# Gated cross-attention followed by a gated expert-choice mixture-of-experts feed-forward layer

A Trainium2 kernel in Tile, and a series of changes to it. Each change is traced through the code, then its result is given.

The first phase walks 64 batch elements in a software pipeline: `stage_a` normalizes and projects a group of four, `stacks` loads the split query and key rows, `stage_s` finds row maxima, `stage_p` forms the softmax and its weighted values, and `stage_r` normalizes again and scores the router. TensorE does the products in PSUM, ScalarE the exponentials and most copies, VectorE and GpSimd the arithmetic, and many float32 operands are split into two or three narrower parts so that the sums keep their precision. The second phase finds, per expert, the exact threshold for the top 1,024 tokens by a bitwise search and turns ranks into positions. The third phase gathers each expert's rows, runs the feed-forward layer and adds the scaled result into `out` by indirect DMA. Tile pools hand out slots by tag, and Tile orders the engines from the reads and writes of each tile.

## The inputs

The reference program's inputs, by name, type and shape:

~~~text
x: float32 [64, 128, 256]
ctx_1024: float32 [64, 128, 256]
mask_BxS2_ik0: int32 [64, 128]
g_xattn: float32 [1]
g_ffn: float32 [1]
L0_xattn_Wq: float32 [256, 256]
L0_xattn_bq: float32 [256]
L0_xattn_Wk: float32 [256, 256]
L0_xattn_bk: float32 [256]
L0_xattn_Wv: float32 [256, 256]
L0_xattn_bv: float32 [256]
L0_ffn_Wg: float32 [8, 256]
L0_ffn_W1: float32 [8, 512, 256]
L0_ffn_W2: float32 [8, 256, 512]
L0_ffn_W3: float32 [8, 512, 256]
~~~

## The kernel

This version passes the check below.

~~~python
import math
from contextlib import ExitStack
import concourse.bass as bass
import concourse.tile as tile
from concourse import bass_isa, mybir
from concourse._compat import with_exitstack
from concourse.masks import make_identity
F32 = mybir.dt.float32
F32R = mybir.dt.float32r
BF16 = mybir.dt.bfloat16
F16 = mybir.dt.float16
I32 = mybir.dt.int32
AF = mybir.ActivationFunctionType
ALU = mybir.AluOpType
AX = mybir.AxisListType
PSUM = bass.MemoryType.PSUM
DRAM = bass.MemoryType.DRAM
P = 128
B, S, D = 64, 128, 256
N = B * S
H, DH = 16, 16
E, HID = 8, 512
CAP = N // E
GB = 4
NG = B // GB
GT = GB * S
ROW = D + E
EPS = 1e-5
SCALE = 1.0 / math.sqrt(10.0)
FAR = 16384.0
@with_exitstack
def gated_xattn_moe_kernel(
    ctx: ExitStack,
    tc: tile.TileContext,
    x: bass.AP,
    ctxT: bass.AP,
    mask: bass.AP,
    g_xattn: bass.AP,
    g_ffn: bass.AP,
    wq: bass.AP,
    bq: bass.AP,
    wk: bass.AP,
    bk: bass.AP,
    wv: bass.AP,
    bv: bass.AP,
    wg: bass.AP,
    w1: bass.AP,
    w2: bass.AP,
    w3: bass.AP,
    consts: bass.AP,
    out: bass.AP,
):
    nc = tc.nc
    cp = ctx.enter_context(tc.tile_pool(name="const", bufs=1))
    dram = ctx.enter_context(tc.tile_pool(name="dram", bufs=1, space=DRAM))
    table = dram.tile([N, ROW], F32, name="table")
    ident = cp.tile([P, P], F32, name="ident")
    make_identity(nc, ident)
    tg = cp.tile([P, 2], F32, name="tg")
    ones = cp.tile([P, P], F32, name="ones")
    nc.vector.memset(ones, 1.0)
    ones_bf = cp.tile([P, P], BF16, name="ones_bf")
    nc.vector.memset(ones_bf, 1.0)
    before = cp.tile([P, P], F32, name="before")
    nc.gpsimd.memset(before, 1.0)
    nc.gpsimd.affine_select(
        out=before, in_=before, compare_op=ALU.is_gt, fill=0.0, base=0,
        pattern=[[1, P]], channel_multiplier=-1,
    )
    before_bf = cp.tile([P, P], BF16, name="before_bf")
    nc.vector.tensor_copy(before_bf, before)
    neg_half = cp.tile([P, GB], F32, name="neg_half")
    nc.vector.memset(neg_half, -0.5)
    scores = cp.tile([P, E, B], F32, name="scores")
    wts = {}
    def load_expert(e):
        w1_sb = wp.tile([P, 2, HID], F32, name="w1_sb", tag="w1")
        w3_sb = wp.tile([P, 2, HID], F32, name="w3_sb", tag="w3")
        w2_sb = wp.tile([P, HID // P, D], F32, name="w2_sb", tag="w2")
        nc.sync.dma_start(out=w1_sb, in_=w1[e])
        nc.sync.dma_start(out=w3_sb, in_=w3[e])
        nc.sync.dma_start(out=w2_sb, in_=w2[e])
        wts[e] = (w1_sb, w3_sb, w2_sb)
    def split_expert(e):
        pairs = []
        for i, t in enumerate(wts.pop(e)):
            h = wp.tile(list(t.shape), F32R, name=f"wh{i}", tag=f"wh{i}")
            l = wp.tile(list(t.shape), F32R, name=f"wl{i}", tag=f"wl{i}")
            for c in range(2):
                cs = slice(c * t.shape[1] // 2, (c + 1) * t.shape[1] // 2)
                nc.scalar.copy(h[:, cs], t[:, cs])
                nc.gpsimd.tensor_tensor(l[:, cs], t[:, cs], h[:, cs].bitcast(F32), ALU.subtract)
            pairs.append((h, l))
        return pairs
    with ExitStack() as ph1:
        def pool(name, bufs, **kw):
            return ph1.enter_context(tc.tile_pool(name=name, bufs=bufs, **kw))
        c1 = pool("const1", 1)
        xp = pool("xload", 3)
        lp = pool("load", 2)
        ps_mm = pool("ps_mm", 2, space=PSUM)
        ph0 = ExitStack()
        st0 = ph0.enter_context(tc.tile_pool(name="stage", bufs=1))
        cst = c1.tile([P, 4], F32, name="cst")
        nc.sync.dma_start(out=cst, in_=consts)
        gates = c1.tile([P, 2], F32, name="gates")
        nc.sync.dma_start(out=gates[:, 0:1], in_=g_xattn.to_broadcast([P, 1]))
        nc.sync.dma_start(out=gates[:, 1:2], in_=g_ffn.to_broadcast([P, 1]))
        x_ld, c_ld = {}, {}
        def load_group(g):
            x_g = xp.tile([P, GB, D], F32, name="x_g", tag="x_g")
            nc.sync.dma_start(
                out=x_g, in_=x[g * GT : (g + 1) * GT, :].rearrange("(t p) d -> p t d", p=P)
            )
            c_g = lp.tile([P, 2, GT], F32, name="c_g", tag="c_g")
            nc.sync.dma_start(out=c_g, in_=ctxT[g])
            x_ld[g], c_ld[g] = x_g, c_g
        load_group(0)
        raw = {}
        for nm, src in (("k", wk), ("q", wq), ("v", wv)):
            t = st0.tile([P, 2, D], F32, name=f"w{nm}_raw")
            nc.sync.dma_start(out=t, in_=src.rearrange("(c p) d -> p c d", p=P))
            raw[nm] = t
        braw = st0.tile([3, 3, D], F32, name="braw")
        for i, src in enumerate((bq, bk, bv)):
            nc.sync.dma_start(out=braw[:, i, :], in_=src.to_broadcast([3, D]))
        mi = st0.tile([B, S], I32, name="mi")
        nc.sync.dma_start(out=mi, in_=mask.rearrange("o (b s) -> (o b) s", s=S))
        mr = st0.tile([3 * NG, GT], I32, name="mr")
        for i in range(3):
            nc.sync.dma_start(
                out=mr[i * NG : (i + 1) * NG], in_=mask.rearrange("o (g k) -> (o g) k", k=GT)
            )
        wg_sb = c1.tile([P, 2, E], F32, name="wg_sb")
        nc.sync.dma_start(out=wg_sb, in_=wg)
        nc.scalar.activation(tg, gates, AF.Tanh)
        neg_id = c1.tile([P, P], BF16, name="neg_id")
        nc.vector.tensor_scalar(neg_id, ident, -1.0, None, ALU.mult)
        id_bf = c1.tile([P, P], BF16, name="id_bf")
        nc.vector.tensor_copy(id_bf, ident)
        ones_w = c1.tile([3, GT], BF16, name="ones_w")
        nc.vector.memset(ones_w, 1.0)
        wq_s = c1.tile([P, 2, D], F32, name="wq_s")
        nc.vector.tensor_scalar(
            wq_s.rearrange("p c (d h) -> p c d h", h=H),
            raw["q"].rearrange("p c (h d) -> p c d h", h=H), SCALE, None, ALU.mult,
        )
        wk_f = st0.tile([P, 2, D], F32, name="wk_f")
        nc.vector.tensor_copy(
            wk_f.rearrange("p c (d h) -> p c d h", h=H),
            raw["k"].rearrange("p c (h d) -> p c d h", h=H),
        )
        wv_f = st0.tile([P, 2, D], F32, name="wv_f")
        nc.vector.tensor_scalar(wv_f, raw["v"], tg[:, 0:1], None, ALU.mult)
        def two(t, nm):
            h = c1.tile([P, 2, D], F32R, name=f"{nm}_h")
            l = c1.tile([P, 2, D], F32R, name=f"{nm}_l")
            nc.vector.tensor_copy(h, t)
            nc.vector.tensor_tensor(l, t, h.bitcast(F32), ALU.subtract)
            return h, l
        wk_2 = two(wk_f, "wk")
        wv_2 = two(wv_f, "wv")
        bf = st0.tile([3, 3, D], F32, name="bf")
        for i in range(2):
            src = braw[:, i, :].rearrange("p (h d) -> p d h", h=H)
            dst = bf[:, i, :].rearrange("p (d h) -> p d h", h=H)
            nc.vector.tensor_scalar(dst, src, SCALE if i == 0 else 1.0, None, ALU.mult)
        nc.vector.tensor_scalar(bf[:, 2, :], braw[:, 2, :], tg[0:3, 0:1], None, ALU.mult)
        b_parts = c1.tile([3, 3, D], BF16, name="b_parts")
        bp = [st0.tile([3, 3, D], BF16, name=f"bp{i}") for i in range(3)]
        rest = st0.tile([3, 3, D], F32, name="rest")
        nc.vector.tensor_copy(bp[0], bf)
        nc.vector.tensor_tensor(rest, bf, bp[0], ALU.subtract)
        nc.vector.tensor_copy(bp[1], rest)
        nc.vector.tensor_tensor(bp[2], rest, bp[1], ALU.subtract)
        nc.vector.tensor_scalar(b_parts, bp[0], cst[0:3, 1:2], None, ALU.mult)
        for i in (1, 2):
            pick = st0.tile([3, 3, D], BF16, name=f"pick{i}")
            nc.vector.tensor_scalar(pick, bp[i], cst[0:3, 1 + i : 2 + i], None, ALU.mult)
            nc.vector.tensor_tensor(b_parts, b_parts, pick, ALU.add)
        mf = st0.tile([B, S], F32, name="mf")
        nc.vector.tensor_scalar(mf, mi, 0.0, None, ALU.not_equal)
        some = st0.tile([B, 1], F32, name="some")
        nc.vector.tensor_reduce(some, mf, AX.X, ALU.max)
        some_w = st0.tile([B, P], F32, name="some_w")
        nc.vector.tensor_copy(some_w, some.to_broadcast([B, P]))
        live_ps = ps_mm.tile([P, GT], F32, name="live_ps", tag="mm")
        nc.tensor.matmul(live_ps[:, :B], some_w, ident[:B, :B], start=True, stop=True)
        live = c1.tile([P, B], F32, name="live")
        nc.vector.tensor_copy(live, live_ps[:, :B])
        live_bf = c1.tile([3, B], BF16, name="live_bf")
        nc.vector.tensor_copy(live_bf, live[0:3, :])
        mb = st0.tile([3 * NG, GT], BF16, name="mb")
        nc.vector.tensor_scalar(mb, mr, 0.0, cst[: 3 * NG, 0:1], ALU.is_equal, ALU.mult)
        mb_d = dram.tile([3, N], BF16, name="mb_d")
        nc.sync.dma_start(out=mb_d.rearrange("t (g k) -> (t g) k", k=GT), in_=mb)
        ph0.close()
        kp = pool("stack", 1)
        qp1 = pool("parts", 1)
        ap1 = pool("projA", 1)
        vp = pool("vals", 3)
        pp = pool("post", 2)
        sp = pool("small", 4)
        hp = pool("head", 3)
        ps_s = pool("ps_s", 2, space=PSUM)
        ps_t = pool("ps_t", 2, space=PSUM)
        ps_o = pool("ps_o", 2, space=PSUM)
        HT2 = 2 * P
        NR, MR, XR = 96, 99, 102
        NST = 4
        qst = [kp.tile([P, H, HT2], BF16, name=f"qst{i}") for i in range(NST)]
        kst = [kp.tile([P, H, HT2], BF16, name=f"kst{i}") for i in range(NST)]
        for t in (x for pair in zip(qst, kst) for x in pair):
            nc.gpsimd.memset(t[NR:], 1.0)
        def layernorm(dst, src, keep=None):
            st = sp.tile([P, GB, 6], F32, name="st", tag="st")
            mv = sp.tile([P, GB, 2], F32, name="mv", tag="mv")
            for j in range(GB):
                nc.vector.bn_stats(st[:, j, :], src[:, j, :])
                nc.vector.bn_aggr(mv[:, j, :], st[:, j, :])
            nm = sp.tile([P, GB], F32, name="nm", tag="nm")
            nc.gpsimd.tensor_scalar(nm, mv[:, :, 0], -1.0, None, ALU.mult)
            ve = sp.tile([P, GB], F32, name="ve", tag="ve")
            nc.gpsimd.tensor_scalar(ve, mv[:, :, 1], EPS, None, ALU.add)
            rstd = sp.tile([P, GB], F32, name="rstd", tag="rstd")
            nc.gpsimd.tensor_tensor(rstd, ve, neg_half, ALU.pow)
            if keep is not None:
                nc.gpsimd.tensor_tensor(rstd, rstd, keep, ALU.mult)
            for j in range(GB):
                nc.gpsimd.tensor_scalar(
                    dst[:, j, :], src[:, j, :], nm[:, j : j + 1], rstd[:, j : j + 1],
                    ALU.add, ALU.mult,
                )
        def transpose_rows(dst, src, c):
            ps = ps_mm.tile([P, GT], F32, name="ps_tr", tag="mm")
            for j in range(GB):
                nc.tensor.transpose(
                    ps[:, j * P : (j + 1) * P], src[:, j, c * P : (c + 1) * P], ident
                )
            nc.scalar.copy(dst[:, c, :], ps)
        def three(ps, outs):
            for t in range(3):
                nc.scalar.copy(outs[t], ps)
                if t < 2:
                    nc.tensor.matmul(
                        ps, neg_id, outs[t], start=False, stop=True, skip_group_check=True
                    )
        vals, halves_q, halves_k, x1s = {}, {}, {}, {}
        def stage_a(g):
            box = {}
            def norm():
                if g + 1 < NG:
                    load_group(g + 1)
                xn = ap1.tile([P, GB, D], F32, name="xn", tag="xn")
                layernorm(xn, x_ld[g], live[:, g * GB : (g + 1) * GB])
                box["xn"] = xn
                ch = ap1.tile([P, 2, GT], F32R, name="ch", tag="ch")
                cl = ap1.tile([P, 2, GT], F32R, name="cl", tag="cl")
                c_g = c_ld.pop(g)
                for c in range(2):
                    nc.vector.tensor_copy(ch[:, c], c_g[:, c])
                    nc.gpsimd.tensor_tensor(
                        cl[:, c], c_g[:, c], ch[:, c].bitcast(F32), ALU.subtract
                    )
                box["c"] = ch, cl
                box["xnT"] = ap1.tile([P, 2, GT], F32, name="xnT", tag="xnT")
                box["q"] = qp1.tile([P, 3, 2, GT], BF16, name="q_parts", tag="q_parts")
                box["k"] = qp1.tile([P, 3, 2, GT], BF16, name="k_parts", tag="k_parts")
                box["qd"] = dram.tile([3, DH, H, GT], BF16, name=f"qd{g}")
                box["kd"] = dram.tile([3, DH, H, GT], BF16, name=f"kd{g}")
                va = vp.tile([P, GB, H, 50], BF16, name="va", tag="va")
                nc.gpsimd.memset(va[:, :, :, 48:49], 1.0)
                vals[g] = va
            def turn(c):
                transpose_rows(box["xnT"], box["xn"], c)
            def query(c):
                ps = ps_mm.tile([P, GT], F32, name="pq", tag="mm")
                cs = slice(c * P, (c + 1) * P)
                nc.tensor.matmul(
                    ps, b_parts[:, 0, cs],
                    live_bf[:, g * GB : (g + 1) * GB].unsqueeze(2).to_broadcast([3, GB, P]),
                    start=True, stop=False,
                )
                for cc in range(2):
                    nc.tensor.matmul(
                        ps, wq_s[:, cc, cs], box["xnT"][:, cc, :], start=False, stop=(cc == 1)
                    )
                three(ps, [box["q"][:, t, c, :] for t in range(3)])
            def key(c):
                ps = ps_mm.tile([P, GT], F32, name="pk", tag="mm")
                cs = slice(c * P, (c + 1) * P)
                ch, cl = box["c"]
                nc.tensor.matmul(ps, b_parts[:, 1, cs], ones_w, start=True, stop=False)
                n = 0
                for w, a in ((wk_2[0], ch), (wk_2[1], ch), (wk_2[0], cl)):
                    for cc in range(2):
                        nc.tensor.matmul(
                            ps, w[:, cc, cs], a[:, cc, :], start=False, stop=(n == 5)
                        )
                        n += 1
                three(ps, [box["k"][:, t, c, :] for t in range(3)])
            def value(jj):
                ps = ps_mm.tile([P, 2, D], F32, name="pv", tag="mm")
                ch, cl = box["c"]
                nc.tensor.matmul(
                    ps, ones_w[:, :P], b_parts[:, 2, :].unsqueeze(1).to_broadcast([3, 2, D]),
                    start=True, stop=False,
                )
                for i in range(2):
                    tok = slice((2 * jj + i) * P, (2 * jj + i + 1) * P)
                    n = 0
                    for a, w in ((ch, wv_2[0]), (cl, wv_2[0]), (ch, wv_2[1])):
                        for cc in range(2):
                            nc.tensor.matmul(
                                ps[:, i], a[:, cc, tok], w[:, cc, :],
                                start=False, stop=(i == 1 and n == 5),
                            )
                            n += 1
                va = vals[g]
                v4 = ps.rearrange("p j (h d) -> p j h d", d=DH)
                for t in range(3):
                    out_t = va[:, 2 * jj : 2 * jj + 2, :, t * DH : (t + 1) * DH]
                    nc.scalar.copy(out_t, v4)
                    if t < 2:
                        for i in range(2):
                            nc.tensor.matmul(
                                v4[:, i], neg_id, out_t[:, i], start=False, stop=True,
                                skip_group_check=True,
                            )
            def put(nm):
                for t in range(3):
                    nc.sync.dma_start(
                        out=box[nm + "d"][t].rearrange("(c d) h k -> (d h) c k", c=2),
                        in_=box[nm][:, t],
                    )
            return [
                norm, lambda: key(0), lambda: key(1), lambda: put("k"),
                lambda: turn(0), lambda: turn(1), lambda: query(0), lambda: query(1),
                lambda: put("q"), lambda: value(0), lambda: value(1),
            ], box
        def stacks(hf, box):
            g = hf // 2
            tok = slice((hf % 2) * HT2, (hf % 2 + 1) * HT2)
            q, k = qst[hf % NST], kst[hf % NST]
            r = 0
            for n in (3, 2, 1):
                nc.sync.dma_start(
                    out=k[r : r + DH * n], in_=box["kd"][0:n, :, :, tok],
                )
                nc.sync.dma_start(
                    out=q[r : r + DH * n],
                    in_=box["qd"][3 - n, :, :, tok].unsqueeze(0).to_broadcast([n, DH, H, HT2]),
                )
                r += DH * n
            nc.sync.dma_start(
                out=k[NR:MR],
                in_=mb_d[:, hf * HT2 : (hf + 1) * HT2].unsqueeze(1).to_broadcast([3, H, HT2]),
            )
            halves_q[hf], halves_k[hf] = q, k
        mx_of = {}
        def stage_s(b):
            hf, i2 = b // 2, b % 2
            tok = slice(i2 * P, (i2 + 1) * P)
            def bank(i):
                if i2 == 0 and i == 0:
                    mx_of[hf] = sp.tile([P, 2, H], F32, name="mx", tag="mx")
                q, k = halves_q[hf], halves_k[hf]
                sc = ps_s.tile([P, 4, P], F32, name="sc", tag="sc")
                for m in range(4):
                    h = 4 * i + m
                    nc.tensor.matmul(
                        sc[:, m, :], q[:MR, h, tok], k[:MR, h, tok], start=True, stop=True
                    )
                nc.vector.tensor_reduce(
                    mx_of[hf][:, i2, 4 * i : 4 * i + 4], sc, AX.X, ALU.max
                )
            def finish():
                mx = mx_of.pop(hf)
                nm = sp.tile([P, 2, 3, H], BF16, name="nmx", tag="nmx")
                neg = sp.tile([P, 2, H], F32, name="neg", tag="neg")
                nc.gpsimd.tensor_scalar(neg, mx, -1.0, None, ALU.mult)
                nc.gpsimd.tensor_scalar(nm[:, :, 0, :], mx, -1.0, None, ALU.mult)
                nc.gpsimd.tensor_tensor(neg, neg, nm[:, :, 0, :], ALU.subtract)
                nc.gpsimd.tensor_scalar(nm[:, :, 1, :], neg, 1.0, None, ALU.mult)
                nc.gpsimd.tensor_tensor(nm[:, :, 2, :], neg, nm[:, :, 1, :], ALU.subtract)
                mt = ps_mm.tile([3 * H, 2, P], BF16, name="mt", tag="mm")
                for i in range(2):
                    nc.tensor.transpose(
                        mt[:, i, :], nm[:, i].rearrange("p t h -> p (t h)"), id_bf
                    )
                ms = sp.tile([3 * H, 2, P], BF16, name="ms", tag="ms")
                nc.scalar.copy(ms, mt)
                nc.sync.dma_start(out=halves_q[hf][MR:XR], in_=ms)
            ps = [lambda i=i: bank(i) for i in range(4)]
            if i2 == 1:
                ps.append(finish)
            return ps
        def stage_p(b):
            g, j = b // GB, b % GB
            hf, i2 = b // 2, b % 2
            tok = slice(i2 * P, (i2 + 1) * P)
            box = {}
            def score(i):
                if i == 0 and j == 0:
                    x1s[g] = pp.tile([P, GB, D], F32, name="x1_g", tag="x1_g")
                q, k = halves_q[hf], halves_k[hf]
                st = ps_t.tile([P, 4, P], F32, name="sct", tag="sct")
                for m in range(4):
                    h = 4 * i + m
                    nc.tensor.matmul(
                        st[:, m, :], k[:XR, h, tok], q[:XR, h, tok], start=True, stop=True
                    )
                pf = hp.tile([P, 4, P], F32, name="pf", tag="pf")
                nc.scalar.activation(pf, st, AF.Exp)
                phi = hp.tile([P, 4, P], F16, name="phi", tag="phi")
                nc.scalar.activation(phi, st, AF.Exp)
                plo = hp.tile([P, 4, P], F16, name="plo", tag="plo")
                eng = nc.gpsimd if i % 2 else nc.vector
                eng.tensor_tensor(plo, pf, phi, ALU.subtract)
                box[i] = phi, plo
            def weigh(i):
                if i % 2 == 0:
                    box["po"] = ps_o.tile([P, 8, 50], F32, name="po", tag="po")
                if i == 0:
                    box["at"] = hp.tile([P, H, DH], F32, name="at", tag="at")
                po = box["po"]
                phi, plo = box.pop(i)
                for m in range(4):
                    h = 4 * i + m
                    o = po[:, h % 8, 0:49]
                    v = vals[g][:, j, h, 0:49]
                    nc.tensor.matmul(o, phi[:, m, :], v, start=True, stop=False)
                    nc.tensor.matmul(o, plo[:, m, :], v, start=False, stop=True)
                if i % 2 == 1:
                    hs = slice(4 * i - 4, 4 * i + 4)
                    rden = sp.tile([P, 8], F32, name="rden", tag="rden")
                    nc.vector.reciprocal(rden, po[:, :, 48])
                    rs = sp.tile([P, 8, DH], F32, name="rs", tag="rs")
                    nc.vector.tensor_reduce(
                        rs, po[:, :, 0:48].rearrange("p h (t d) -> p h d t", t=3), AX.X, ALU.add
                    )
                    nc.vector.tensor_tensor(
                        box["at"][:, hs, :], rs,
                        rden.unsqueeze(2).to_broadcast([P, 8, DH]), ALU.mult,
                    )
                if i == 3:
                    nc.gpsimd.tensor_tensor(
                        x1s[g][:, j, :], box["at"].rearrange("p h d -> p (h d)"),
                        x_ld[g][:, j, :], ALU.add,
                    )
            return score, weigh
        def stage_r(g):
            box = {}
            def norm():
                x_ld.pop(g)
                x1_g = x1s.pop(g)
                rows = slice(g * GT, (g + 1) * GT)
                nc.sync.dma_start(
                    out=out[rows, :].rearrange("(t p) d -> p t d", p=P), in_=x1_g
                )
                xn2 = pp.tile([P, GB, D], F32, name="xn2", tag="xn2")
                layernorm(xn2, x1_g)
                nc.sync.dma_start(
                    out=table[rows, 0:D].rearrange("(t p) d -> p t d", p=P), in_=xn2
                )
                box["xn2"] = xn2
                box["xn2T"] = pp.tile([P, 2, GT], F32, name="xn2T", tag="xn2T")
            def route():
                xn2T = box["xn2T"]
                ps = ps_mm.tile([P, GT], F32, name="ps_rt", tag="mm")
                for j in range(GB):
                    for cc in range(2):
                        nc.tensor.matmul(
                            ps[:, j * E : (j + 1) * E],
                            xn2T[:, cc, j * P : (j + 1) * P], wg_sb[:, cc, :],
                            start=(cc == 0), stop=(cc == 1),
                        )
                nc.vector.tensor_copy(
                    scores[:, :, g * GB : (g + 1) * GB],
                    ps[:, : GB * E].rearrange("p (t e) -> p e t", e=E),
                )
            return [
                norm, lambda: transpose_rows(box["xn2T"], box["xn2"], 0),
                lambda: transpose_rows(box["xn2T"], box["xn2"], 1), route,
            ]
        AHEAD_A, AHEAD_S = 9, 3
        a_queue, box_of = [], {}
        late = None
        r_queue = []
        for b in range(-AHEAD_A, B + 6):
            ab = b + AHEAD_A
            if ab % GB == 0 and ab // GB < NG:
                pieces, bx = stage_a(ab // GB)
                box_of[ab // GB] = bx
                a_queue += pieces
            todo = []
            sb = b + AHEAD_S
            need = b + AHEAD_S + 2
            pre = []
            if need % 2 == 0 and 0 <= need < B:
                pre.append(lambda hf=need // 2: stacks(hf, box_of[hf // 2]))
            s_pieces = stage_s(sb) if 0 <= sb < B else []
            p_now = stage_p(b) if 0 <= b < B else None
            if b >= GB and b % GB == 0 and b // GB - 1 < NG:
                r_queue += stage_r(b // GB - 1)
            na = -(-len(a_queue) // (GB - ab % GB))
            a_now, a_queue = a_queue[:na], a_queue[na:]
            r_now, r_queue = r_queue[:1], r_queue[1:]
            fill = a_now + r_now
            for f in pre:
                f()
            for i in range(4):
                if p_now:
                    p_now[0](i)
                if s_pieces:
                    s_pieces.pop(0)()
                if late is not None:
                    late()
                    late = None
                n = -(-len(fill) // (4 - i))
                for f in fill[:n]:
                    f()
                fill = fill[n:]
                if p_now:
                    late = lambda w=p_now[1], i=i: w(i)
            for f in s_pieces:
                f()
    wp = ctx.enter_context(tc.tile_pool(name="ffn_w", bufs=2))
    load_expert(0)
    tg_over_z = cp.tile([P, E], F32, name="tg_over_z")
    lo = cp.tile([P, E, B], BF16, name="lo")
    hi = cp.tile([P, E, B], BF16, name="hi")
    it8 = cp.tile([P, E], BF16, name="it8")
    it128w = cp.tile([P, P, 16], BF16, name="it128w")
    tile0 = cp.tile([P, B], BF16, name="tile0")
    part = cp.tile([P, 1], F32, name="part")
    with tc.tile_pool(name="sel", bufs=1) as sl, tc.tile_pool(
        name="sel2", bufs=2
    ) as sl2, tc.tile_pool(name="ps_sel", bufs=1, space=PSUM) as ps_sel, tc.tile_pool(
        name="ps_cnt", bufs=2, space=PSUM
    ) as ps_cnt:
        nc.gpsimd.iota(it8, pattern=[[1, E]], base=0, channel_multiplier=0,
                       allow_small_or_imprecise_dtypes=True)
        nc.gpsimd.iota(it128w, pattern=[[1, P], [0, 16]], base=0, channel_multiplier=0,
                       allow_small_or_imprecise_dtypes=True)
        nc.gpsimd.iota(tile0, pattern=[[P, B]], base=0, channel_multiplier=0,
                       allow_small_or_imprecise_dtypes=True)
        nc.gpsimd.iota(part, pattern=[[0, 1]], base=0, channel_multiplier=1,
                       allow_small_or_imprecise_dtypes=True)
        carry = sl.tile([P, E, B], F32, name="carry")
        nc.gpsimd.memset(carry, 1.0)
        nc.gpsimd.memset(carry[:, :, 0:1], 0.0)
        def wide(t):
            return t.unsqueeze(2).to_broadcast([P, E, B])
        top = sl.tile([P, E], F32, name="top")
        nc.vector.tensor_reduce(top, scores, AX.X, ALU.max)
        gtop = sl.tile([P, E], F32, name="gtop")
        nc.gpsimd.partition_all_reduce(gtop, top, P, bass_isa.ReduceOp.max)
        ex = sl.tile([P, E, B], F32, name="ex")
        nc.vector.tensor_tensor(ex, scores, wide(gtop), ALU.subtract)
        nc.scalar.activation(ex, ex, AF.Exp)
        exT = sl.tile([P, B, E], F32, name="exT")
        nc.scalar.copy(exT, ex.rearrange("p e t -> p t e"))
        nc.sync.dma_start(
            out=table[:, D:ROW].rearrange("(t p) e -> p t e", p=P), in_=exT
        )
        def reached(thr):
            cmp = sl2.tile([P, E, B], F32, name="cmp", tag="cmp")
            nc.vector.tensor_tensor(cmp, scores, wide(thr), ALU.is_ge)
            own = sl2.tile([P, E], F32, name="own", tag="own")
            nc.vector.tensor_reduce(own, cmp, AX.X, ALU.add)
            cnt = ps_cnt.tile([P, E], F32, name="cnt", tag="cnt")
            nc.tensor.matmul(cnt, ones, own, start=True, stop=True)
            return cnt
        zero = sl.tile([P, E], F32, name="zero")
        nc.vector.memset(zero, 0.0)
        cnt = reached(zero)
        thr = sl.tile([P, E], I32, name="thr")
        nc.vector.tensor_scalar(thr, cnt, CAP - 0.5, -1.0, ALU.is_lt, ALU.mult)
        for bit in range(30, -1, -1):
            cand = sl2.tile([P, E], I32, name="cand", tag="cand")
            nc.vector.tensor_scalar(cand, thr, 1 << bit, None, ALU.bitwise_xor)
            cnt = reached(cand.bitcast(F32))
            flip = sl2.tile([P, E], I32, name="flip", tag="flip")
            nc.vector.tensor_scalar(
                flip, cnt, CAP - 0.5, float(1 << bit), ALU.is_ge, ALU.mult
            )
            nc.vector.tensor_tensor(thr, thr, flip, ALU.bitwise_xor)
        thr_f = thr.bitcast(F32)
        above = sl.tile([P, E, B], BF16, name="above")
        nc.vector.tensor_tensor(above, scores, wide(thr_f), ALU.is_gt)
        on = sl.tile([P, E, B], BF16, name="on")
        nc.vector.tensor_tensor(on, scores, wide(thr_f), ALU.is_equal)
        def ranks(sel, name):
            flat = sel.rearrange("p e t -> p (e t)")
            own = ps_sel.tile([P, E * B], F32, name=f"own_{name}")
            nc.tensor.matmul(own, before_bf, flat, start=True, stop=True)
            tot = ps_sel.tile([P, E * B], F32, name=f"tot_{name}")
            nc.tensor.matmul(tot, ones_bf, flat, start=True, stop=True)
            inc = sl.tile([P, E, B], F32, name=f"inc_{name}")
            incf = inc.rearrange("p e t -> p (e t)")
            nc.vector.tensor_tensor_scan(
                incf, carry.rearrange("p e t -> p (e t)"), tot, 0.0, ALU.mult, ALU.add
            )
            rank = sl.tile([P, E, B], F32, name=f"rank_{name}")
            rankf = rank.rearrange("p e t -> p (e t)")
            nc.vector.tensor_tensor(rankf, incf, tot, ALU.subtract)
            nc.vector.tensor_tensor(rankf, rankf, own, ALU.add)
            return rank, inc
        rank_a, inc_a = ranks(above, "a")
        rank_o, _ = ranks(on, "o")
        n_above = sl.tile([P, E], F32, name="n_above")
        nc.vector.tensor_copy(n_above, inc_a[:, :, B - 1])
        nc.vector.tensor_tensor(rank_o, rank_o, wide(n_above), ALU.add)
        def flat(t):
            return t.rearrange("p e t -> p (e t)")
        pos = sl.tile([P, E, B], F32, name="pos")
        nc.vector.scalar_tensor_tensor(
            flat(rank_a), flat(rank_a), FAR, flat(above), ALU.subtract, ALU.mult
        )
        nc.vector.scalar_tensor_tensor(
            flat(rank_o), flat(rank_o), FAR, flat(on), ALU.subtract, ALU.mult
        )
        nc.vector.scalar_tensor_tensor(
            flat(pos), flat(rank_a), FAR, flat(rank_o), ALU.add, ALU.add
        )
        exs = sl.tile([P, E, B], F32, name="exs")
        nc.vector.scalar_tensor_tensor(
            flat(exs), flat(pos), CAP - 0.5, flat(ex), ALU.is_lt, ALU.mult
        )
        zown = sl.tile([P, E], F32, name="zown")
        nc.vector.tensor_reduce(zown, exs, AX.X, ALU.add)
        z = ps_cnt.tile([P, E], F32, name="z", tag="cnt")
        nc.tensor.matmul(z, ones, zown, start=True, stop=True)
        nc.vector.reciprocal(tg_over_z, z)
        nc.vector.tensor_scalar(tg_over_z, tg_over_z, tg[:, 1:2], None, ALU.mult)
        pos_i = sl.tile([P, E, B], I32, name="pos_i")
        nc.vector.tensor_copy(pos_i, pos)
        hi_i = sl.tile([P, E, B], I32, name="hi_i")
        nc.vector.tensor_scalar(hi_i, pos_i, 7, None, ALU.logical_shift_right)
        lo_i = sl.tile([P, E, B], I32, name="lo_i")
        nc.vector.tensor_scalar(lo_i, pos_i, P - 1, None, ALU.bitwise_and)
        nc.vector.tensor_copy(hi, hi_i)
        nc.vector.tensor_copy(lo, lo_i)
    NT = CAP // P
    HT = NT // 2
    NH = HID // P
    HW = HT * P
    with tc.tile_pool(name="idx", bufs=2) as ip, tc.tile_pool(
        name="hot", bufs=2
    ) as op, tc.tile_pool(name="rows", bufs=2 * NT) as rp, tc.tile_pool(
        name="ffn", bufs=2
    ) as fp, tc.tile_pool(name="ybuf", bufs=4) as yp, tc.tile_pool(
        name="ps_idx", bufs=1, space=PSUM
    ) as ps_idx, tc.tile_pool(name="ps_x", bufs=1, space=PSUM) as ps_x, tc.tile_pool(
        name="ps_h", bufs=2, space=PSUM
    ) as ps_h, tc.tile_pool(name="ps_y", bufs=2, space=PSUM) as ps_y:
        def gather(e):
            hot_hi = op.tile([P, B, NT], BF16, name="hot_hi", tag="hot_hi")
            nc.vector.tensor_tensor(
                hot_hi,
                hi[:, e, :].unsqueeze(2).to_broadcast([P, B, NT]),
                it8.unsqueeze(1).to_broadcast([P, B, NT]),
                ALU.is_equal,
            )
            val = op.tile([P, B, 2, NT], BF16, name="val", tag="val")
            nc.vector.tensor_tensor(
                val[:, :, 0, :], hot_hi,
                tile0.unsqueeze(2).to_broadcast([P, B, NT]), ALU.mult,
            )
            nc.vector.tensor_scalar(val[:, :, 1, :], hot_hi, part, None, ALU.mult)
            ps = ps_idx.tile([P, 2 * NT], F32, name="ps_i", tag="idx")
            LB = 16
            for q in range(B // LB):
                hot = op.tile([P, P, LB], BF16, name="hot_lo", tag="hot_lo")
                nc.vector.tensor_tensor(
                    hot,
                    lo[:, e, LB * q : LB * (q + 1)].unsqueeze(1).to_broadcast([P, P, LB]),
                    it128w[:, :, :LB],
                    ALU.is_equal,
                )
                for t in range(LB):
                    b = LB * q + t
                    nc.tensor.matmul(
                        ps, hot[:, :, t], val[:, b].rearrange("p a h -> p (a h)"),
                        start=(b == 0), stop=(b == B - 1),
                    )
            both = ip.tile([P, 2 * NT], F32, name="both", tag="both")
            nc.vector.tensor_copy(both, ps)
            idx = ip.tile([P, NT], I32, name="idx", tag="idx")
            nc.vector.tensor_tensor(idx, both[:, :NT], both[:, NT:], ALU.add)
            rows = []
            for t in range(NT):
                row = rp.tile([P, ROW], F32, name="row", tag="row")
                nc.gpsimd.indirect_dma_start(
                    out=row, out_offset=None, in_=table,
                    in_offset=bass.IndirectOffsetOnAxis(ap=idx[:, t : t + 1], axis=0),
                )
                rows.append(row)
            return idx, rows
        def turn(rows, half):
            mine = rows[half * HT : (half + 1) * HT]
            xh = fp.tile([P, 2, HW], F32R, name="xh", tag="xh")
            xl = fp.tile([P, 2, HW], F32R, name="xl", tag="xl")
            for c in range(2):
                ps = ps_x.tile([P, HW], F32, name="ps_xt", tag="xt")
                for t in range(HT):
                    nc.tensor.transpose(
                        ps[:, t * P : (t + 1) * P], mine[t][:, c * P : (c + 1) * P], ident
                    )
                nc.scalar.copy(xh[:, c, :], ps)
                nc.vector.tensor_tensor(xl[:, c, :], ps, xh[:, c, :].bitcast(F32), ALU.subtract)
            return xh, xl
        def up(w, x2):
            (w1h, w1l), (w3h, w3l), _ = w
            xh, xl = x2
            hh = fp.tile([P, NH, HW], F32R, name="hh", tag="hh")
            hl = fp.tile([P, NH, HW], F32R, name="hl", tag="hl")
            for k in range(NH):
                ks = slice(k * P, (k + 1) * P)
                p1 = ps_h.tile([P, HW], F32, name="p1", tag="p1")
                p3 = ps_h.tile([P, HW], F32, name="p3", tag="p3")
                for ps, wh, wl in ((p1, w1h, w1l), (p3, w3h, w3l)):
                    n = 0
                    for a, b in ((wh, xh), (wl, xh), (wh, xl)):
                        for c in range(2):
                            nc.tensor.matmul(
                                ps, a[:, c, ks], b[:, c, :], start=(n == 0), stop=(n == 5)
                            )
                            n += 1
                act = fp.tile([P, HW], F32, name="act", tag="act")
                nc.scalar.activation(act, p1, AF.Silu)
                hf = fp.tile([P, HW], F32, name="hf", tag="hf")
                nc.vector.tensor_tensor(hf, act, p3, ALU.mult)
                nc.scalar.copy(hh[:, k, :], hf)
                nc.vector.tensor_tensor(hl[:, k, :], hf, hh[:, k, :].bitcast(F32), ALU.subtract)
            return hh, hl
        def down(e, half, idx, rows, w, h2):
            w2h, w2l = w[2]
            hh, hl = h2
            for t in range(HT):
                n = half * HT + t
                py = ps_y.tile([P, D], F32, name="py", tag="py")
                i = 0
                for a, b in ((hh, w2h), (hl, w2h), (hh, w2l)):
                    for k in range(NH):
                        nc.tensor.matmul(
                            py, a[:, k, t * P : (t + 1) * P], b[:, k, :],
                            start=(i == 0), stop=(i == 3 * NH - 1),
                        )
                        i += 1
                y = yp.tile([P, D], F32, name="y", tag="y")
                nc.vector.tensor_scalar(
                    y, py, rows[n][:, D + e : D + e + 1], tg_over_z[:, e : e + 1],
                    ALU.mult, ALU.mult,
                )
                nc.gpsimd.indirect_dma_start(
                    out=out,
                    out_offset=bass.IndirectOffsetOnAxis(ap=idx[:, n : n + 1], axis=0),
                    in_=y, in_offset=None, compute_op=ALU.add,
                )
        ready = gather(0)
        w = split_expert(0)
        pend = None
        for e in range(E):
            idx, rows = ready
            for half in range(2):
                x2 = turn(rows, half)
                h2 = up(w, x2)
                if half == 0 and e + 1 < E:
                    load_expert(e + 1)
                    ready = gather(e + 1)
                    wn = split_expert(e + 1)
                if pend is not None:
                    down(*pend)
                pend = (e, half, idx, rows, w, h2)
            if e + 1 < E:
                w = wn
        down(*pend)
def _consts(np, ml_dtypes):
    a = np.float32(-1e9).astype(ml_dtypes.bfloat16).astype(np.float32)
    b = np.float32(-1e9 - float(a)).astype(ml_dtypes.bfloat16).astype(np.float32)
    c = np.float32(-1e9 - float(a) - float(b))
    assert float(c) == float(c.astype(ml_dtypes.bfloat16))
    out = np.zeros((P, 4), np.float32)
    out[: 3 * NG, 0] = np.repeat([a, b, c], NG)
    out[:3, 1:4] = np.eye(3)
    return out
def kernel(**inputs):
    import ml_dtypes
    import numpy as np
    import concourse.bacc as bacc
    from concourse.bass_utils import run_bass_kernel_spmd
    v = {k: np.asarray(a) for k, a in inputs.items()}
    def halves(a):
        return a.reshape(*a.shape[:-2], a.shape[-2] // P, P, a.shape[-1]).swapaxes(-3, -2)
    ctx = v["ctx_1024"].reshape(NG, GB, S, 2, P).transpose(0, 4, 3, 1, 2).reshape(NG, P, 2, GT)
    given = {
        "x": v["x"].reshape(N, D),
        "ctxT": ctx,
        "mask": v["mask_BxS2_ik0"].reshape(1, N),
        "g_xattn": v["g_xattn"].reshape(1, 1),
        "g_ffn": v["g_ffn"].reshape(1, 1),
        "wq": v["L0_xattn_Wq"],
        "bq": v["L0_xattn_bq"].reshape(1, D),
        "wk": v["L0_xattn_Wk"],
        "bk": v["L0_xattn_bk"].reshape(1, D),
        "wv": v["L0_xattn_Wv"],
        "bv": v["L0_xattn_bv"].reshape(1, D),
        "wg": halves(v["L0_ffn_Wg"].T),
        "w1": halves(v["L0_ffn_W1"].swapaxes(1, 2)),
        "w2": halves(v["L0_ffn_W2"].swapaxes(1, 2)),
        "w3": halves(v["L0_ffn_W3"].swapaxes(1, 2)),
        "consts": _consts(np, ml_dtypes),
    }
    nc = bacc.Bacc("TRN2", target_bir_lowering=False, num_devices=1)
    arrays, args = {}, []
    for name, a in given.items():
        a = np.ascontiguousarray(a)
        arrays[f"in_{name}"] = a
        args.append(
            nc.dram_tensor(
                f"in_{name}", a.shape, mybir.dt.from_np(a.dtype), kind="ExternalInput"
            ).ap()
        )
    args.append(nc.dram_tensor("out_0", (N, D), F32, kind="ExternalOutput").ap())
    with tile.TileContext(nc) as tc:
        gated_xattn_moe_kernel(tc, *args)
    r = run_bass_kernel_spmd(nc, [arrays], core_ids=[0])
    return np.asarray(r.results[0]["out_0"]).reshape(B, S, D)
~~~

## The check

Each version is built for the chip and then run in the instruction-level simulator with its race detector on. The run must end, and the outputs must be finite and agree with the reference within bounds. A version can fail by a data race (a PSUM bank conflict among them), a semaphore race, a deadlock, NaN or inf, wrong values, a read of memory that it has not written, or a refusal by the build. The simulator fills memory that was never written with NaN and refuses most reads of bytes that still belong to an earlier tile. Tile gives a tile its slot at its first write; tiles of one tag take their slots in the order in which the code first writes them, while other ready work may be reordered; a deadlock over slots is found when the kernel is built.

## Change 1, to the kernel above

~~~diff
--- before.py
+++ after.py
@@ -824,7 +824,7 @@
             ).ap()
         )
     args.append(nc.dram_tensor("out_0", (N, D), F32, kind="ExternalOutput").ap())
-    with tile.TileContext(nc) as tc:
+    with tile.TileContext(nc, linearize=True) as tc:
         gated_xattn_moe_kernel(tc, *args)
     r = run_bass_kernel_spmd(nc, [arrays], core_ids=[0])
     return np.asarray(r.results[0]["out_0"]).reshape(B, S, D)
~~~

The change passes `linearize=True` to `tile.TileContext`, so that instructions keep the order in which the code writes them. Two things are to be checked: whether every read of the `x_g` tile whose slot `load_group(g + 1)` takes comes earlier in the written order, and whether every read of the `va` tile whose slot the memset in `norm` takes comes earlier as well.

`stage_a(g)` is queued when `ab = b + AHEAD_A` equals `4*g`, so its `norm` runs at `b = 4*g - 9`. `norm` of group 2, at `b = -1`, calls `load_group(3)`, which writes the fourth `x_g`. `xp = pool("xload", 3)` has three slots, taken by groups 0, 1 and 2. Group 0's tile is still to be read as `x_ld[g][:, j, :]` in `weigh(3)` of blocks 0 to 3; the last of these sits in `late` until `b = 4`.

With the written order kept, those reads stand behind the load. The load waits for group 0's slot, the slot waits for the reads, and the reads wait for the load to go first. Groups 1 and 2 are read later still, so 0 of 3 slots can come free.

The memset of group 3's `va` comes at `b = 3`, `i = 0`, ahead of block 3's own `weigh` calls, which read group 0's `va`; `vals` also has three slots. This is a second circle, but it lies four iterations after the load, so the load is met first.

Verdict: it deadlocks.

Result: the version deadlocked.

~~~text
DeadlockException: Deadlock detected!
Tile x_g_601 (needed by I-602, InstDMACopy from kernel.py::112) is waiting for a slot of tag 'x_g' (without tag= or offset=, a tile's tag is its name) of pool 'xload' (bufs=3); all of that tag's slots are held by x_g_225, x_g_375, x_g_99.
If the tiles on a line above must be live at the same time, raise bufs= for their tag or give some of them another tag.
  line 827, in kernel: with tile.TileContext(nc, linearize=True) as tc:
~~~

## Change 2, to the kernel above

~~~diff
--- before.py
+++ after.py
@@ -341,7 +341,8 @@
         def stacks(hf, box):
             g = hf // 2
             tok = slice((hf % 2) * HT2, (hf % 2 + 1) * HT2)
-            q, k = qst[hf % NST], kst[hf % NST]
+            q = kp.tile([P, H, HT2], BF16, name="qst", tag="qst")
+            k = kp.tile([P, H, HT2], BF16, name="kst", tag="kst")
             r = 0
             for n in (3, 2, 1):
                 nc.sync.dma_start(
~~~

The change makes `stacks` take a new `q` and `k` tile from `kp`, under tags `qst` and `kst`, instead of cycling through the preallocated lists. Two things are to be checked: whether rows `NR:MR` of `q` and `MR:XR` of `k` are written in those tiles before the matmuls read them, and whether one slot per tag lets consecutive halves follow each other without a deadlock.

In a tile that `stacks` takes, `q` is written in rows 0 to 95 by the three loads and in `MR:XR` by `finish`; `k` is written in rows 0 to 98. The memset covers only the list tiles, so rows 96 to 98 of `q` and 99 to 101 of `k` are read unwritten. That fault needs a run to show. With one slot per tag, `stacks(hf + 1)` waits for the `score` reads of half `hf`, which need nothing of the later half, so reordering can serve that wait.

The eight list tiles also stay in `kp`. Each tile is 16·256·2 = 8,192 bytes per partition, and ten of them make 81,920. The other SBUF pools up to `small` take 124,192, including 10,528 for `cp`, which stays open and holds `it128w`, `lo` and `hi`. The Trainium skill, "SBUF — State Buffer", gives 224 − 16 = 208 KiB usable, 212,992 bytes. That leaves at most 6,880, while `head` needs three buffers of 5,120 bytes, 15,360. The build cannot place `head`, and no instruction runs.

Verdict: the build refuses it.

Result: the version was refused by the build.

~~~text
ValueError: Not enough space for pool "head" with 15 kb per partition, max_allocated=0 in MemoryType.SB. There was 6.5625 kb per partition left
  Pool allocated at kernel.py:97
  line 829, in kernel: gated_xattn_moe_kernel(tc, *args)
~~~

## Change 3, to the kernel above

~~~diff
--- before.py
+++ after.py
@@ -96,7 +96,7 @@
         def pool(name, bufs, **kw):
             return ph1.enter_context(tc.tile_pool(name=name, bufs=bufs, **kw))
         c1 = pool("const1", 1)
-        xp = pool("xload", 3)
+        xp = pool("xload", 5)
         lp = pool("load", 2)
         ps_mm = pool("ps_mm", 2, space=PSUM)
         ph0 = ExitStack()
@@ -200,6 +200,7 @@
         ap1 = pool("projA", 1)
         vp = pool("vals", 3)
         pp = pool("post", 2)
+        pp1 = pool("post1", 1)
         sp = pool("small", 4)
         hp = pool("head", 3)
         ps_s = pool("ps_s", 2, space=PSUM)
@@ -458,13 +459,13 @@
                 nc.sync.dma_start(
                     out=out[rows, :].rearrange("(t p) d -> p t d", p=P), in_=x1_g
                 )
-                xn2 = pp.tile([P, GB, D], F32, name="xn2", tag="xn2")
+                xn2 = pp1.tile([P, GB, D], F32, name="xn2", tag="xn2")
                 layernorm(xn2, x1_g)
                 nc.sync.dma_start(
                     out=table[rows, 0:D].rearrange("(t p) d -> p t d", p=P), in_=xn2
                 )
                 box["xn2"] = xn2
-                box["xn2T"] = pp.tile([P, 2, GT], F32, name="xn2T", tag="xn2T")
+                box["xn2T"] = pp1.tile([P, 2, GT], F32, name="xn2T", tag="xn2T")
             def route():
                 xn2T = box["xn2T"]
                 ps = ps_mm.tile([P, GT], F32, name="ps_rt", tag="mm")
~~~

The change raises `xload` from three buffers to five and moves `xn2` and `xn2T` from `post` to a new one-buffer pool, `post1`. Two things are to be checked: whether the pools open together in the first phase still fit in SBUF, and whether the single slots of `xn2` and `xn2T` are released by one group's transposes, table store and `route` before the next group needs them.

Per partition, `x_g` is 4·256·4 = 4,096 bytes, and so are `x1_g`, `xn2` and `xn2T`. `xload` grows from 12,288 to 20,480 bytes. `post` held three tags in two buffers, 24,576; it now holds `x1_g` alone, 8,192, and `post1` holds two tags in one buffer, 8,192. The gain of 8,192 in one pool equals the saving in the others. With `cp` 10,528, `const1` 13,824, `load` 8,192, `stack` 65,536, `parts` 12,288, `projA` 16,384, `vals` 19,200, `small` 6,912 and `head` 15,360, the sum is 205,088 bytes, under the 212,992 of 208 KiB.

`r_now` takes one piece per iteration. `stage_r(g)` is queued at `b = 4*g + 4`: `norm` runs there, the two `transpose_rows` at `4*g + 5` and `4*g + 6`, and `route` at `4*g + 7`. The next `layernorm` into `xn2` comes at `4*g + 8`, after the table store and both transposes; the next write of `xn2T` comes at `4*g + 9`, after `route`. Every reader of the old tile precedes the new tile's first write and needs nothing from it, so each single slot is released.

Verdict: it passes the check.

Result: the version passed the check.

## Change 4, on top of change 3

~~~diff
--- before.py
+++ after.py
@@ -825,7 +825,7 @@
             ).ap()
         )
     args.append(nc.dram_tensor("out_0", (N, D), F32, kind="ExternalOutput").ap())
-    with tile.TileContext(nc) as tc:
+    with tile.TileContext(nc, linearize=True) as tc:
         gated_xattn_moe_kernel(tc, *args)
     r = run_bass_kernel_spmd(nc, [arrays], core_ids=[0])
     return np.asarray(r.results[0]["out_0"]).reshape(B, S, D)
~~~

The change passes `linearize=True` to `tile.TileContext`, on top of five `xload` buffers and the one-buffer `post1` pool. Two things are to be checked: whether every read of the `x_g` tile whose slot `load_group(g + 1)` takes precedes that load in the written order, and whether every read of the `va` tile of group `g - 3` precedes the memset of `va` in `norm`.

`norm` of group `g` runs at `b = 4*g - 9` and calls `load_group(g + 1)`. With five slots the new `x_g` takes the slot of group `g - 4`. That tile is last read by `weigh(3)` of block `4*g - 13`, which `late` holds until `b = 4*g - 12`. The load is three iterations behind this read, so the `x_g` slots turn over in the written order.

`vp = pool("vals", 3)` has three slots, taken by groups 0, 1 and 2 when `norm` of group 3 reaches `nc.gpsimd.memset(va[:, :, :, 48:49], 1.0)` at `b = 3`. `fill` has three pieces there, so `norm` is called at `i = 0`, right after `late()` has run `weigh(3)` of block 2. Block 3 belongs to group 0: its `weigh(0)` to `weigh(2)` run at `i = 1` to `3`, and `weigh(3)` at `b = 4`, each reading `vals[g][:, j, h, 0:49]`.

The memset waits for group 0's slot, the slot waits for those four `weigh` calls, and the fixed order places them behind the memset. Groups 1 and 2 are read later still, so none of the three slots comes free.

Verdict: it deadlocks.

Result: the version deadlocked.

~~~text
DeadlockException: Deadlock detected!
Tile va_1204 (needed by I-1205, InstMemset from kernel.py::273) is waiting for a slot of tag 'va' (without tag= or offset=, a tile's tag is its name) of pool 'vals' (bufs=3); all of that tag's slots are held by va_265, va_415, va_641.
If the tiles on a line above must be live at the same time, raise bufs= for their tag or give some of them another tag.
  line 828, in kernel: with tile.TileContext(nc, linearize=True) as tc:
~~~

## Change 5, to the kernel above

~~~diff
--- before.py
+++ after.py
@@ -195,7 +195,7 @@
         mb_d = dram.tile([3, N], BF16, name="mb_d")
         nc.sync.dma_start(out=mb_d.rearrange("t (g k) -> (t g) k", k=GT), in_=mb)
         ph0.close()
-        kp = pool("stack", 1)
+        kp = pool("stack", 4)
         qp1 = pool("parts", 1)
         ap1 = pool("projA", 1)
         vp = pool("vals", 3)
@@ -207,11 +207,10 @@
         ps_o = pool("ps_o", 2, space=PSUM)
         HT2 = 2 * P
         NR, MR, XR = 96, 99, 102
-        NST = 4
-        qst = [kp.tile([P, H, HT2], BF16, name=f"qst{i}") for i in range(NST)]
-        kst = [kp.tile([P, H, HT2], BF16, name=f"kst{i}") for i in range(NST)]
-        for t in (x for pair in zip(qst, kst) for x in pair):
-            nc.gpsimd.memset(t[NR:], 1.0)
+        for i in range(4):
+            for nm in ("qst", "kst"):
+                t = kp.tile([P, H, HT2], BF16, name=nm, tag=nm)
+                nc.gpsimd.memset(t[NR:], 1.0)
         def layernorm(dst, src, keep=None):
             st = sp.tile([P, GB, 6], F32, name="st", tag="st")
             mv = sp.tile([P, GB, 2], F32, name="mv", tag="mv")
@@ -302,18 +301,16 @@
             def value(jj):
                 ps = ps_mm.tile([P, 2, D], F32, name="pv", tag="mm")
                 ch, cl = box["c"]
-                nc.tensor.matmul(
-                    ps, ones_w[:, :P], b_parts[:, 2, :].unsqueeze(1).to_broadcast([3, 2, D]),
-                    start=True, stop=False,
-                )
                 for i in range(2):
                     tok = slice((2 * jj + i) * P, (2 * jj + i + 1) * P)
+                    nc.tensor.matmul(
+                        ps[:, i], ones_w[:, :P], b_parts[:, 2, :], start=True, stop=False
+                    )
                     n = 0
                     for a, w in ((ch, wv_2[0]), (cl, wv_2[0]), (ch, wv_2[1])):
                         for cc in range(2):
                             nc.tensor.matmul(
-                                ps[:, i], a[:, cc, tok], w[:, cc, :],
-                                start=False, stop=(i == 1 and n == 5),
+                                ps[:, i], a[:, cc, tok], w[:, cc, :], start=False, stop=(n == 5)
                             )
                             n += 1
                 va = vals[g]
@@ -341,7 +338,8 @@
         def stacks(hf, box):
             g = hf // 2
             tok = slice((hf % 2) * HT2, (hf % 2 + 1) * HT2)
-            q, k = qst[hf % NST], kst[hf % NST]
+            q = kp.tile([P, H, HT2], BF16, name="qst", tag="qst")
+            k = kp.tile([P, H, HT2], BF16, name="kst", tag="kst")
             r = 0
             for n in (3, 2, 1):
                 nc.sync.dma_start(
~~~

The change allocates `qst` and `kst` by tag from a four-buffer `kp`, memsets four tiles of each up front, takes new ones in `stacks`, and starts each half of `ps` in `value` separately. Two things are to be checked: whether the constant-one rows are written in the tiles that the matmuls read, and whether the written-bits of `ps[:, 0]` survive until its `neg_id` matmuls.

The loop writes 1.0 into rows 96 to 127 of four `qst` and four `kst` tiles, which fills the four slots of each tag. `stacks(0)` then takes a fifth `qst`, a new tile whose first write lands in a slot that a memset tile owned. Into this `q` go 48 + 32 + 16 rows, 0 to 95, and later rows 99 to 101 from `finish`. `bank` in `stage_s(0)`, at `b = -3`, reads `q[:MR, h, tok]`, rows 0 to 98. Rows 96 to 98 still belong to the memset tile, and the simulator refuses the read. `k[:MR, h, tok]` is covered, since the mask load fills its rows 96 to 98. On a chip the bytes hold 1.0, so this place alone would do no harm.

`ps` fills one 2,048-byte bank. The `start=True` of `ps[:, 1]` clears the bits of `ps[:, 0]`, so its first `neg_id` matmul overwrites the sum instead of adding. This second fault comes earlier in the written order, at `b = -6`, but yields only wrong numbers, compared after the end; the refused read stops the run before that.

Verdict: it reads memory that it has not written, or goes out of bounds.

Result: the version read memory that it had not written, or went out of bounds.

~~~text
RuntimeError: Attempt to read data for sbuf tensor qst_370 (id: 71) accessed memory that's potentially conflicting with
  - qst_209 (line 212, id: 49)
~~~

## Change 6, to the kernel above

~~~diff
--- before.py
+++ after.py
@@ -207,11 +207,10 @@
         ps_o = pool("ps_o", 2, space=PSUM)
         HT2 = 2 * P
         NR, MR, XR = 96, 99, 102
-        NST = 4
-        qst = [kp.tile([P, H, HT2], BF16, name=f"qst{i}") for i in range(NST)]
-        kst = [kp.tile([P, H, HT2], BF16, name=f"kst{i}") for i in range(NST)]
-        for t in (x for pair in zip(qst, kst) for x in pair):
-            nc.gpsimd.memset(t[NR:], 1.0)
+        for i in range(4):
+            for nm in ("qst", "kst"):
+                t = kp.tile([P, H, HT2], BF16, name=nm, tag=nm)
+                nc.gpsimd.memset(t[NR:], 1.0)
         def layernorm(dst, src, keep=None):
             st = sp.tile([P, GB, 6], F32, name="st", tag="st")
             mv = sp.tile([P, GB, 2], F32, name="mv", tag="mv")
@@ -302,18 +301,16 @@
             def value(jj):
                 ps = ps_mm.tile([P, 2, D], F32, name="pv", tag="mm")
                 ch, cl = box["c"]
-                nc.tensor.matmul(
-                    ps, ones_w[:, :P], b_parts[:, 2, :].unsqueeze(1).to_broadcast([3, 2, D]),
-                    start=True, stop=False,
-                )
                 for i in range(2):
                     tok = slice((2 * jj + i) * P, (2 * jj + i + 1) * P)
+                    nc.tensor.matmul(
+                        ps[:, i], ones_w[:, :P], b_parts[:, 2, :], start=True, stop=False
+                    )
                     n = 0
                     for a, w in ((ch, wv_2[0]), (cl, wv_2[0]), (ch, wv_2[1])):
                         for cc in range(2):
                             nc.tensor.matmul(
-                                ps[:, i], a[:, cc, tok], w[:, cc, :],
-                                start=False, stop=(i == 1 and n == 5),
+                                ps[:, i], a[:, cc, tok], w[:, cc, :], start=False, stop=(n == 5)
                             )
                             n += 1
                 va = vals[g]
@@ -341,7 +338,8 @@
         def stacks(hf, box):
             g = hf // 2
             tok = slice((hf % 2) * HT2, (hf % 2 + 1) * HT2)
-            q, k = qst[hf % NST], kst[hf % NST]
+            q = kp.tile([P, H, HT2], BF16, name="qst", tag="qst")
+            k = kp.tile([P, H, HT2], BF16, name="kst", tag="kst")
             r = 0
             for n in (3, 2, 1):
                 nc.sync.dma_start(
~~~

The change allocates `qst` and `kst` by tag from the one-buffer `kp`, memsets four tiles of each up front, takes new ones in `stacks`, and starts each half of `ps` in `value` separately. Two things are to be checked: whether the `neg_id` matmuls find the written-bits of `ps[:, 0]` set, and whether each tile from `stacks` has its constant-one rows written before they are read.

`ps` is 2·256·4 = 2,048 bytes, one bank. `ps[:, 0]` is summed first; the `start=True` of `ps[:, 1]` then clears the written-bits of the whole bank. The first `neg_id` matmul on `v4[:, 0]`, with `start=False`, finds clear bits and overwrites the sum. This is a fault, but it produces wrong numbers that are compared only after the run has ended.

`kp` has one buffer, so the four memset `qst` tiles pass through one slot in turn, each written in rows 96 to 127. `stacks(0)` takes a new `qst` in that slot. Its loads write rows 0 to 95 of `q`, and `finish` writes rows 99 to 101. `stage_s(0)` reads `q[:MR, h, tok]`, rows 0 to 98, so rows 96 to 98 are bytes that still belong to the fourth memset tile. The matching `k[:MR, h, tok]` is complete, with the mask in rows 96 to 98.

The simulator refuses this read of `q` at the first matmul of `bank` and the run stops there, ahead of any comparison. On a chip those rows would still hold 1.0, so the read itself would be harmless.

Verdict: it reads memory that it has not written, or goes out of bounds.

Result: the version read memory that it had not written, or went out of bounds.

~~~text
RuntimeError: Attempt to read data for sbuf tensor qst_370 (id: 71) accessed memory that's potentially conflicting with
  - qst_221 (line 212, id: 55)
~~~

## Change 7, to the kernel above

~~~diff
--- before.py
+++ after.py
@@ -96,7 +96,7 @@
         def pool(name, bufs, **kw):
             return ph1.enter_context(tc.tile_pool(name=name, bufs=bufs, **kw))
         c1 = pool("const1", 1)
-        xp = pool("xload", 3)
+        xp = pool("xload", 5)
         lp = pool("load", 2)
         ps_mm = pool("ps_mm", 2, space=PSUM)
         ph0 = ExitStack()
~~~

The change raises the `xload` pool from three buffers to five and leaves every other pool as it was. Two things are to be checked: whether the two additional `x_g` slots fit in SBUF beside all the other pools open in the first phase, and whether each `x_g` keeps its group's rows until the residual add in `weigh` has read them.

One `x_g` is 4·256·4 = 4,096 bytes per partition, so `xload` goes from 12,288 to 20,480 bytes. The other SBUF pools opened before `head` are `cp` 10,528 (it stays open and includes `it128w`, `lo` and `hi`), `const1` 13,824, `load` 8,192, `stack` 65,536, `parts` 12,288, `projA` 16,384, `vals` 19,200, `post` 24,576 and `small` 6,912; `stage` is closed by then. Together with `xload` they take 197,920.

The Trainium skill, "SBUF — State Buffer", gives 224 KiB less 16 KiB of DMA scratch, 212,992 bytes. That leaves at most 15,072. `head` holds `pf` 2,048, `phi` 1,024, `plo` 1,024 and `at` 1,024, 5,120 bytes in three buffers, 15,360. It is the last SBUF pool of the phase and does not fit.

The rows themselves are kept: `x_g` of group `g` is last read in `weigh(3)` at `b = 4*g + 4`, and with five slots its successor is loaded by `norm` of group `g + 4` at `b = 4*g + 7`. That order is never used, because the build stops at `head`.

Verdict: the build refuses it.

Result: the version was refused by the build.

~~~text
ValueError: Not enough space for pool "head" with 15 kb per partition, max_allocated=0 in MemoryType.SB. There was 14.5625 kb per partition left
  Pool allocated at kernel.py:97
  line 828, in kernel: gated_xattn_moe_kernel(tc, *args)
~~~
